# A change to a kernel

A Trainium2 kernel in raw Bass. Each change is traced through the code before it is run; then its result is given, and at the end why.

## The inputs

From the reference program:

~~~python
kernel_name = 'mk_seq_preln_d1_jaxref_r4_0ed402'
~~~

The reference program's inputs, by name, type and shape:

~~~text
L0_attn_x: float32 [4, 1024, 256]
L0_attn_Wq: float32 [256, 256]
L0_attn_bq: float32 [256]
L0_attn_Wk: float32 [256, 256]
L0_attn_bk: float32 [256]
L0_attn_Wv: float32 [256, 256]
L0_attn_bv: float32 [256]
L0_attn_Wo: float32 [256, 256]
L0_attn_bo: float32 [256]
L0_ffn_norm_weight: float32 [256]
L0_ffn_gate_weight: bfloat16 [8, 256]
L0_ffn_gate_bias: bfloat16 [8]
L0_ffn_mlp1_weight: bfloat16 [8, 512, 256]
L0_ffn_mlp1_bias: bfloat16 [8, 512]
L0_ffn_mlp2_weight: bfloat16 [8, 256, 256]
L0_ffn_mlp2_bias: bfloat16 [8, 256]
~~~

## The kernel

This version passes the check below. Parts that the changes do not touch are left out, as marked.

~~~python
from contextlib import ExitStack
import concourse.bass as bass
from concourse import mybir
FP32 = mybir.dt.float32
FP32R = mybir.dt.float32r
BF16 = mybir.dt.bfloat16
INT32 = mybir.dt.int32
ALU = mybir.AluOpType
ACT = mybir.ActivationFunctionType
AX_X = mybir.AxisListType.X
P = 128
B, L, E = 4, 1024, 256
H, HD = 16, 16
NE, TOPK, FI = 8, 2, 256
LIMIT, ALPHA, EPS = 7.0, 1.702, 1e-5
CT = E // P
TT = L // P
HG = 4
NG = H // HG
KT = L // P
STEPS = NG * KT
C = 512
NCH = L // C
TC = C // P
NF = 2 * NE
SROWS = 6 * HD
MROWS = 2
VW = HD + 1
SCALE = HD ** -0.5
SAFE_SCORE = 60.0
Q_PARTS = (0, 0, 0, 1, 1, 2)
K_PARTS = (0, 1, 2, 0, 1, 0)
def looped(value):
    return not isinstance(value, int)
def block_kernel(nc, x, wqk, bqk, wv, bv, wo, bo, nw, gate, gate_b, w1, b1, w2, b2, rope, ident_in, heads_in, rank_in,
                 out, safe_score=SAFE_SCORE):
    PREP = {}
    POST = {}
    EXPERTS = {}
    def place(table, step, half, *stages):
        table.setdefault((step, half), []).extend(stages)
    place(PREP, 0, 0, ("x_in", 0))
    place(PREP, 1, 0, ("stats1", 0))
    place(PREP, 1, 1, ("rstd1", 0))
    place(PREP, 2, 1, ("xn", 0))
    place(PREP, 3, 1, ("xT", 0))
    place(PREP, 4, 0, ("xT", 1))
    for a, t in enumerate((5, 8, 11, 15)):
        place(PREP, t, 0, ("qk", a))
        place(PREP, t, 1, ("rope", a))
        place(PREP, t + 2, 0, ("part1", a))
        place(PREP, t + 2, 1, ("length", a))
        place(PREP, t + 3, 0, ("part2", a))
        place(PREP, t + 3, 1, ("part3", a))
    place(PREP, 18, 0, ("v", 0))
    place(PREP, 21, 0, ("v", 1))
    place(PREP, 19, 1, ("guard", 0))
    place(POST, 0, 1, ("x1_in", 0))
    place(POST, 2, 0, ("x1_b", 0))
    place(POST, 6, 0, ("wo", 0))
    place(POST, 7, 0, ("wo", 1))
    place(POST, 8, 0, ("stats2", 0))
    place(POST, 8, 1, ("rstd2", 0))
    place(POST, 9, 1, ("xc", 0))
    place(POST, 10, 0, ("ss", 0))
    place(POST, 10, 1, ("ms", 0))
    place(POST, 11, 0, ("rrms", 0))
    place(POST, 11, 1, ("nf", 0))
    place(POST, 12, 0, ("nfT", 0))
    place(POST, 12, 1, ("logits", 0))
    place(POST, 13, 0, ("gates1", 0))
    place(POST, 13, 1, ("etop", 0))
    place(POST, 14, 0, ("gates2", 0))
    place(POST, 16, 0, ("combT", 0))
    place(POST, 16, 1, ("b2", 0))
    place(POST, 17, 0, ("b2", 1))
    FFN0, LAG = 13, 4
    for f in range(NF + LAG):
        step = FFN0 + f * 3 // 2
        if f >= LAG:
            place(EXPERTS, step, 0, ("down", f - LAG))
        if 1 <= f <= NF:
            place(EXPERTS, step, 0, ("tanh", f - 1))
            place(EXPERTS, step, 1, ("hidden", f - 1))
        if f < NF:
            place(EXPERTS, step, 1, ("up", f))
    FINAL = step
    place(EXPERTS, FINAL, 1, ("final", 0))
    FILLS = ("xT", "qk", "v", "length", "wo", "nfT", "logits", "combT", "b2")
    PREP_FILLS = sum(st in FILLS for l in PREP.values() for st, _ in l)
    POST_FILLS = sum(st in FILLS for l in POST.values() for st, _ in l)
    class Beside:
        def at(self, base, b, n, prep, post):
            self.n, self.last = base, None
            if looped(base) or base:
                for step in range(STEPS):
                    for half in range(2):
                        for _ in self.stages(b, n, step, half, prep, post, False):
                            pass
                self.n = base
        def stages(self, b, n, step, place, prep, post, late):
            todo = []
            after, before, before2 = (b + 1, n), ((b, n - 1) if n else (b - 1, NCH - 1)), (b - 1, n)
            if late:
                todo += [(st, a, before2) for st, a in EXPERTS.get((step + STEPS, place), [])]
            if prep:
                todo += [(st, a, after) for st, a in PREP.get((step, place), [])]
            if post:
                todo += [(st, a, before) for st, a in POST.get((step, place), [])]
                todo += [(st, a, before) for st, a in EXPERTS.get((step, place), [])]
            for st, a, (batch, chunk) in todo:
                k = (self.n, self.last)
                if st in FILLS:
                    self.n, self.last = self.n + 1, (st, a, NCH * batch + chunk)
                yield st, a, batch, chunk, k
    ctx = ExitStack()
    with ctx:
        def sb(name, shape, dt):
            return ctx.enter_context(nc.sbuf_tensor(name, shape, dt))
        def ps(name, shape, dt):
            return ctx.enter_context(nc.psum_tensor(name, shape, dt))
        def sem(name):
            return ctx.enter_context(nc.semaphore(name))
        def scratch(name, shape, dt):
            return nc.dram_tensor(name, shape, dt, kind="Internal").ap()
        qk_scr = scratch("qk_scr", (B, 2, 3, E, L), BF16)
        m_scr = scratch("m_scr", (B, MROWS, H, L), BF16)
        o_scr = scratch("o_scr", (B * NCH, NG, P, C), FP32)
        rec_scr = scratch("rec_scr", (B * NCH, NG, HG, C), FP32)
        wqk_sb = sb("wqk_sb", [P, CT, 2 * E], FP32)
        bqk_sb = sb("bqk_sb", [P, 4], FP32)
        wv_sb = sb("wv_sb", [P, CT, E], FP32)
        bv_sb = sb("bv_sb", [P, E], FP32)
# ... lines 134 to 150 left out
        X = sb("X", [P, TC, E], FP32)
        xn = sb("xn", [P, TC, E], FP32)
        xnT = sb("xnT", [P, CT, C], FP32)
        qb = sb("qb", [P, 2, C], FP32)
# ... lines 155 to 159 left out
        V = sb("V", [P, KT, H, VW], FP32)
# ... lines 161 to 163 left out
        O = sb("O", [P, 2, C], FP32)
# ... lines 165 to 170 left out
        X1s = sb("X1s", [P, 2, TC, E], FP32)
        xc = sb("xc", [P, 2, TC, E], BF16)
        nf = sb("nf", [P, TC, E], BF16)
        x2b = sb("x2b", [P, TC, E], BF16)
        nfT = sb("nfT", [P, CT, C], BF16)
        acc = sb("acc", [P, TC, E], FP32)
        combT = sb("combT", [NE, C], FP32)
        W1 = sb("W1", [P, 2, CT, 2 * FI], BF16)
        W2b = sb("W2b", [P, 2, CT * E], BF16)
# ... lines 180 to 187 left out
        mv1, mv2 = sb("mv1", [P, TC, 2], FP32), sb("mv2", [P, TC, 2], FP32)
        var1, rstd1, var2, rstd2, ss, ms, rrms, top1, top2, pickm, dtop, etop, w_1, w_2 = (
            sb(n, [P, TC], FP32) for n in ("var1", "rstd1", "var2", "rstd2", "ss", "ms", "rrms", "top1", "top2",
                                           "pickm", "dtop", "etop", "w_1", "w_2"))
        sqs = sb("sqs", [P, E], FP32)
        nsq = sb("nsq", [P, 2, 4], FP32)
# ... lines 194 to 200 left out
        S = ps("S", [P, 2, 2 * C], FP32)
        OP = ps("OP", [P, C], FP32)
        A = ps("A", [P, C], FP32)
        BB = ps("BB", [P, C], FP32)
        D = ps("D", [P, C], FP32)
        c_ld, c_set, passed = sem("c_ld"), sem("c_set"), sem("passed")
        d_full = sem("d_full")
# ... lines 208 to 211 left out
        scr_w = [sem("scr_w0"), sem("scr_w1")]
        nrm_red, nsq_s, nsqa_s, bound_s, flag_s = (sem(n) for n in ("nrm_red", "nsq_s", "nsqa_s", "bound_s", "flag_s"))
        vn_s, v_s = sem("vn_s"), sem("v_s")
        ex_ld = [sem("ex_ld0"), sem("ex_ld1")]
# ... lines 216 to 218 left out
        o_ev, o_w, o_r, sum_r, rec_s, rec_w, rec_r, on_s = (
            sem(n) for n in ("o_ev", "o_w", "o_r", "sum_r", "rec_s", "rec_w", "rec_r", "on_s"))
        x1_ld, x1_b, x1_s, stat2, aggr2, var2_s, rstd2_s, xc_s, ss_s, ms_s, rrms_s, nf_s, nfT_s = (
            sem(n) for n in ("x1_ld", "x1_b", "x1_s", "stat2", "aggr2", "var2_s", "rstd2_s", "xc_s", "ss_s", "ms_s",
                             "rrms_s", "nf_s", "nfT_s"))
        gating, dtop_s, etop_s, comb_s, combT_s, acc_s = (
# ... lines 225 to 229 left out
        N_LOADS = 16
        N_CONST_SET = 10
        STACK = 16 * (2 * len(Q_PARTS) + 1)
        EX_STACK = 16 * 2 * len(Q_PARTS)
        GATES1, GATING = 13, 18
        PAIRS = 2 * STEPS
        x_v = x.rearrange("b (n t p) c -> (b n) p t c", p=P, t=TC)
        out_v = out.rearrange("b (n t p) c -> (b n) p t c", p=P, t=TC)
        def wait_apart(engine, *waits):
            for signal, value in waits:
                engine.wait_ge(signal, value)
                engine.sem_inc(passed, 1)
        FILLED0 = NCH * PREP_FILLS
        FILLED1 = FILLED0 + NCH * PREP_FILLS + POST_FILLS
        LOOP_FILLS = NCH * (PREP_FILLS + POST_FILLS)
        FILLED3 = FILLED1 + 2 * LOOP_FILLS
        FILLED4 = FILLED3 + NCH * POST_FILLS
        def run(engine, beside, stage, attend, start, turn):
            beside.at(0, 0, 0, False, False)
            for n in range(NCH):
                for step in range(STEPS):
                    for place in range(2):
                        for now in beside.stages(-1, n, step, place, True, False, False):
                            stage(*now)
            start()
            turn(0)
            def body(b, prep, base):
                beside.at(base, b - 1, NCH - 1, True, looped(b) or b >= 1)
                for n in range(NCH):
                    w = NCH * b + n
                    for s in range(STEPS):
                        def aside(place):
                            for now in beside.stages(b, n, s, place, prep, looped(b) or w >= 1, looped(b) or w >= 2):
                                stage(*now)
                        attend(b, n, s, prep, aside)
                if prep:
                    turn(b + 1)
# ... lines 267 to 270 left out
            beside.at(FILLED4, B - 1, NCH - 1, False, True)
            for step in range(FINAL + 1):
                for place in range(2):
                    attend(B, 0, step, False, None, place)
                    left = (B, 0, step, place, False, True, True) if step < STEPS else (B, 1, step - STEPS, place, False, False, True)
                    for now in beside.stages(*left):
                        stage(*now)
        block = ctx.enter_context(nc.Block())
        @block.sync
        def _(sp):
            loads = (
                (wqk_sb[:, :, :], wqk.rearrange("(c p) n -> p c n", p=P)), (bqk_sb[:, :], bqk),
                (wv_sb[:, :, :], wv.rearrange("(c p) n -> p c n", p=P)), (bv_sb[:, :], bv[None, :].to_broadcast([P, E])),
                (wo_sb[:, :, :], wo.rearrange("(c p) n -> p c n", p=P)), (bo_sb[:, :], bo[None, :].to_broadcast([P, E])),
                (nw_sb[:, :], nw[None, :].to_broadcast([P, E])),
                (gate_sb[:, :, :], gate.rearrange("(c p) n -> p c n", p=P)),
                (gate_b_sb[:, :], gate_b[None, :].to_broadcast([P, NE])),
                (b1_sb[:, :, :, :], b1), (b2_sb[:, :], b2), (cos_sb[:, :], rope[0]), (sin_sb[:, :], rope[1]),
                (ident[:, :], ident_in), (rank[:, :], rank_in[None, :].to_broadcast([P, NE])), (same_head_f[:, :], heads_in),
            )
            assert len(loads) == N_LOADS
            def stack(b, n, g, signal, shifts):
                for blk, (qp, kp) in enumerate(zip(Q_PARTS, K_PARTS)):
                    rows, ch = slice(HD * blk, HD * (blk + 1)), slice(HG * HD * g, HG * HD * (g + 1))
                    sp.dma_start(Qs[rows, g % 2, :, :],
                                 qk_scr[b, 0, qp, ch, C * n:C * (n + 1)].rearrange("(j d) t -> d j t", d=HD)).then_inc(signal, 16)
                    sp.dma_start(Ks[rows, g % 2, :, :],
                                 qk_scr[b, 1, kp, ch, :].rearrange("(j d) t -> d j t", d=HD)).then_inc(signal, 16)
                if shifts:
                    sp.dma_start(Qs[SROWS:SROWS + MROWS, g % 2, :, :],
                                 m_scr[b, :, HG * g:HG * (g + 1), C * n:C * (n + 1)]).then_inc(signal, 16)
            def flag_of(b):
                return sp.value_load(exact_flag[0:1, bass.ds(b, 1)], min_val=0, max_val=1)
            def stage(st, a, bb, n, filling):
                k = filling[0]
                u = NCH * bb + n
                if st == "x_in":
                    if looped(u) or u >= 1:
                        sp.wait_ge(xn_s, TC * u)
                    sp.dma_start(X[:, :, :], x_v[bass.ds(u, 1)].rearrange("o p t c -> (o p) t c")).then_inc(x_ld, 16)
                elif st == "part3":
                    sp.wait_ge(qk_p3, 4 * u + a + 1)
                    sp.dma_start(qk_scr[bb, a // 2, :, P * (a % 2):P * (a % 2 + 1), C * n:C * (n + 1)]
                                 .rearrange("a p t -> p a t"), parts[:, a % 2, :, :]).then_inc(scr_w[a % 2], 16)
                elif st == "x1_in":
                    if looped(bb) or bb:
                        sp.wait_ge(acc_s, 2 * u)
                    sp.dma_start(X1s[:, n, :, :], x_v[bass.ds(u, 1)].rearrange("o p t c -> (o p) t c")).then_inc(x1_ld, 16)
                elif st == "up":
                    e, it = divmod(a, 2)
                    if it == 1 and e + 2 < NE:
                        wait_apart(sp, (m1_mm, 4 * NE * u + 4 * (e + 1)), (w2_s, NE * u + e + 1))
                        load_expert(e + 2)
                    if a == NF - 1:
                        wait_apart(sp, (m1_mm, 4 * NE * (u + 1)), (w2_s, NE * (u + 1)))
                        load_expert(0)
                        load_expert(1)
                elif st == "final":
                    sp.wait_ge(x2_s, 2 * (u + 1))
                    sp.dma_start(out_v[bass.ds(u, 1)].rearrange("o p t c -> (o p) t c"), acc[:, :, :]).then_inc(out_w, 16)
            def load_expert(e):
                sp.dma_start(W1[:, e % 2, :, :], w1[e]).then_inc(w1_ld[e % 2], 16)
                sp.dma_start(W2b[:, e % 2, :], w2[e]).then_inc(w2_ld[e % 2], 16)
            def output_way(b, n, g, kt, place):
                u = NCH * b + n
                G = NG * u + g
# ... lines 337 to 339 left out
                if (kt, place) == (1, 1):
                    wait_apart(sp, (o_w, 16 * (G + 1)))
                    for j in range(HG):
                        r = 32 * j + HD
                        sp.dma_start(sums_c[32 * j:32 * (j + 1), :],
                                     o_scr[bass.ds(u, 1), g, r:r + 1, :].rearrange("o h (j t) -> (o h j) t", t=16)).then_inc(sum_r, 16)
                    if g == 0 and (looped(u) or u >= 1):
                        wait_apart(sp, (x1_s, 2 * u))
                    for j in range(HG):
# ... lines 349 to 354 left out
                if (kt, place) == (4, 0):
                    wait_apart(sp, (rec_w, 16 * (G + 1)))
                    if g % 2 == 0 and (looped(u) or u >= 1 or g):
                        wait_apart(sp, (on_s, 2 * u + g // 2))
                    for j in range(HG):
# ... lines 360 to 363 left out
            def attend(b, n, s, prep, aside, place=None):
                g, kt = divmod(s, KT)
                for pl in range(2) if place is None else (place,):
                    if not (isinstance(b, int) and b == 0 and n == 0 and g == 0) and s < STEPS:
                        if g:
                            output_way(b, n, g - 1, kt, pl) if b is not B or g == 0 else None
# ... lines 370 to 373 left out
                    if aside is not None:
                        aside(pl)
                if aside is not None and kt == KT - 1:
                    done = 2 * KT * (NG * (NCH * b + n) + g + 1)
                    if g < 2 or n == 0:
# ... lines 379 to 384 left out
            def start():
                for slot in range(2):
                    load_expert(slot)
            def turn(b):
                wait_apart(sp, (scr_w[0], 64 * (b + 1)), (scr_w[1], 64 * (b + 1)), (flag_s, b + 1), (m_zero, 16 * B))
                with sp.If(flag_of(b) > 0):
                    if not (isinstance(b, int) and b == 0):
                        wait_apart(sp, (s_done, NCH * PAIRS * b))
                    for n in range(NCH):
# ... lines 394 to 420 left out
        def _(pe):
            mm = nc.tensor.matmul
            def read_of(st, a, u):
                return {"xT": (xnT_s, 2 * u + a + 1), "qk": (qk_b, 4 * u + a + 1), "length": (nrm_red, 4 * u + a + 1),
                        "v": (vn_s, 2 * u + a + 1), "wo": (x1_s, 2 * u + a + 1), "nfT": (nfT_s, u + 1),
                        "logits": (gating, GATING * u + 1), "combT": (combT_s, u + 1), "b2": (acc_s, 2 * u + a + 1)}[st]
            def stage(st, a, bb, n, filling):
# ... lines 428 to 436 left out
                elif st == "qk":
# ... lines 438 to 440 left out
                    last.then_inc(d_full, 1)
                elif st == "length":
                    pe.wait_ge(qk_sq, 4 * u + a + 1)
                    mm(D[:, :], same_head[:, :], sq[:, :], start=True, stop=True).then_inc(d_full, 1)
                elif st == "v":
# ... lines 446 to 449 left out
                    last.then_inc(d_full, 1)
                elif st == "wo":
                    pe.wait_ge(on_s, 2 * (u + 1))
                    for t in range(2):
# ... lines 454 to 457 left out
                    last.then_inc(d_full, 1)
                elif st == "nfT":
                    pe.wait_ge(nf_s, TC * (u + 1))
                    for c in range(CT):
                        for t in range(TC):
                            last = nc.tensor.transpose(D[:, :].bitcast(BF16)[:, C * c + P * t:C * c + P * (t + 1)],
                                                       nf[:, t, P * c:P * (c + 1)], identb[:, :])
                    last.then_inc(d_full, 1)
                elif st == "logits":
                    pe.wait_ge(nfT_s, u + 1)
                    for t in range(TC):
                        for c in range(CT):
                            last = mm(D[:, NE * t:NE * (t + 1)], nfT[:, c, P * t:P * (t + 1)], gate_sb[:, c, :],
                                      start=c == 0, stop=c == CT - 1)
                    last.then_inc(d_full, 1)
                elif st == "combT":
                    pe.wait_ge(comb_s, 3 * (u + 1))
                    for t in range(TC):
                        last = nc.tensor.transpose(D[0:NE, P * t:P * (t + 1)], comb[:, t, :], ident[:, :])
                    last.then_inc(d_full, 1)
                elif st == "b2":
                    pe.wait_ge(combT_s, u + 1)
                    for t in range(2):
                        tok = P * (2 * a + t)
                        last = mm(D[:, E * t:E * (t + 1)], combT[:, tok:tok + P], b2f[:, :], start=True, stop=True)
                    last.then_inc(d_full, 1)
                elif st == "up":
                    expert_up(a, u)
                elif st == "down":
                    expert_down(a, u)
            def expert_up(f, u):
                e, it = divmod(f, 2)
                if it == 0:
                    pe.wait_ge(w1_ld[e % 2], 16 * (4 * u + e // 2 + 1))
                if f == 0:
                    pe.wait_ge(nfT_s, u + 1)
                if f >= LAG:
                    pe.wait_ge(m2_ev, 2 * (NF * u + f - LAG + 1))
                elif f:
                    pe.wait_ge(g_s, NF * u + f)
                for gl, bank in ((0, A), (1, BB)):
                    if gl and f:
                        pe.wait_ge(l_s, NF * u + f)
                    for c in range(CT):
                        last = mm(bank[:, :], W1[:, e % 2, c, FI * gl + P * it:FI * gl + P * (it + 1)], nfT[:, c, :],
                                  start=c == 0, stop=c == CT - 1)
                    last.then_inc(m1_mm, 1)
            def expert_down(m, u):
                e, hh = divmod(m, 2)
                if hh == 0:
                    pe.wait_ge(lo_s, NF * u + m + 2)
                    pe.wait_ge(w2_s, NE * u + e + 1)
                if m + LAG <= NF:
                    pe.wait_ge(g_s, NF * u + m + LAG)
                else:
                    pe.wait_ge(m2_ev, 2 * (NF * u + m))
                for q in range(2):
                    tok = P * (2 * hh + q)
# ... lines 516 to 520 left out
            def scores(b, n, s, j2):
                g, kt = divmod(s, KT)
                u = NCH * b + n
                if j2 == 0 and kt == 0:
                    pe.wait_ge(st_ld[g % 2], STACK * (2 * u + g // 2 + 1))
                if s or n or looped(b) or b:
                    pe.wait_ge(exp_done, PAIRS * u + 2 * s + j2 - 1)
                for i in range(2):
                    j = 2 * j2 + i
                    last = mm(S[:, j2, C * i:C * (i + 1)], Ks[0:SROWS + MROWS, g % 2, j, P * kt:P * (kt + 1)],
                              Qs[0:SROWS + MROWS, g % 2, j, :], start=True, stop=True)
                last.then_inc(s_done, 1)
            def values(b, n, s):
                g, kt = divmod(s, KT)
                u = NCH * b + n
                pe.wait_ge(exp_done, PAIRS * u + 2 * (s + 1))
                if n == 0 and g == 0:
                    pe.wait_ge(v_s, KT * b + kt + 1)
                if kt == 0 and (g or n or looped(b) or b):
                    pe.wait_ge(o_ev, NG * u + g)
                for j in range(HG):
                    last = mm(OP[32 * j:32 * j + VW, :], V[:, kt, HG * g + j, :], probs[:, s % 2, C * j:C * (j + 1)],
                              start=kt == 0, stop=kt == KT - 1)
                last.then_inc(av_done, 1)
            def attend(b, n, s, prep, aside, place=None):
                if aside is None:
                    return
                after = (b, n, s + 1) if s + 1 < STEPS else (b, n + 1, 0) if n + 1 < NCH else None
                if after:
                    scores(*after, 0)
                aside(0)
                if after:
                    scores(*after, 1)
                values(b, n, s)
                aside(1)
            def turn(b):
                wait_apart(pe, (flag_s, b + 1))
                flag = pe.value_load(exact_flag[0:1, bass.ds(b, 1)], min_val=0, max_val=1)
                with pe.If(flag > 0):
                    if not (isinstance(b, int) and b == 0):
                        wait_apart(pe, (exp_done, NCH * PAIRS * b))
                    for n in range(NCH):
# ... lines 563 to 577 left out
                    wait_apart(pe, (m_set, 2 * (b + 1)))
                with pe.If(flag < 1):
                    pe.sem_inc(ex_mm, 128)
                    pe.sem_inc(ex_t, 1)
# ... lines 582 to 587 left out
        def _(act):
            def stage(st, a, bb, n, filling):
                k = filling[0]
                u = NCH * bb + n
                if st == "xT" and a == 0:
                    act.wait_ge(d_full, k + 1)
                    nc.scalar.copy(xnT[:, 0, :], D[:, :]).then_inc(xnT_s, 1)
                elif st == "qk":
                    act.wait_ge(d_full, k + 1)
                    if looped(u) or u or a >= 2:
                        act.wait_ge(qk_sw, 4 * u + a - 1)
                        act.wait_ge(qk_cos, 4 * u + a - 1)
                    nc.scalar.activation(qb[:, a % 2, :], D[:, :], ACT.Identity, bias=bqk_sb[:, a:a + 1]).then_inc(qk_b, 1)
                elif st == "part1":
                    act.wait_ge(qk_rot, 4 * u + a + 1)
                    if looped(u) or u or a >= 2:
                        act.wait_ge(scr_w[a % 2], 32 * u + 16 * (a // 2))
                    nc.scalar.copy(parts[:, a % 2, 0, :], rot[:, a % 2, :]).then_inc(qk_p1, 1)
                    if looped(u) or u or a:
                        act.wait_ge(nrm_red, 4 * u + a)
                    nc.scalar.activation(sq[:, :], rot[:, a % 2, :], ACT.Square).then_inc(qk_sq, 1)
                elif st == "part2":
                    act.wait_ge(qk_r1, 4 * u + a + 1)
                    nc.scalar.copy(parts[:, a % 2, 1, :], sw[:, a % 2, :]).then_inc(qk_p2, 1)
                elif st == "ss":
                    for t in range(TC):
                        act.wait_ge(xc_s, TC * u + t + 1)
                        if t:
                            act.wait_ge(ss_s, TC * u + t)
                        nc.scalar.activation(sqs[:, :], xc[:, n, t, :], ACT.Square, accum_out=ss[:, t:t + 1]).then_inc(ss_s, 1)
                elif st == "nfT":
                    act.wait_ge(d_full, k + 1)
                    nc.scalar.copy(nfT[:, :, :].rearrange("p c t -> p (c t)"), D[:, :].bitcast(BF16)).then_inc(nfT_s, 1)
                elif st == "etop":
                    act.wait_ge(dtop_s, u + 1)
                    nc.scalar.activation(etop[:, :], dtop[:, :], ACT.Exp).then_inc(etop_s, 1)
                elif st == "tanh":
                    act.wait_ge(g_s, NF * u + a + 1)
                    if looped(u) or u or a >= 2:
                        act.wait_ge(act_s, NF * u + a - 1)
                    nc.scalar.activation(th_sb[:, a % 2, :], g_sb[:, a % 2, :], ACT.Tanh, scale=ALPHA / 2).then_inc(th_s, 1)
            def exps(b, n, s, j2):
                u = NCH * b + n
                act.wait_ge(s_done, PAIRS * u + 2 * s + j2 + 1)
                if j2 == 0 and (s >= 2 or n or looped(b) or b):
                    act.wait_ge(av_done, STEPS * u + s - 1)
                nc.scalar.activation(probs[:, s % 2, 2 * C * j2:2 * C * (j2 + 1)], S[:, j2, :], ACT.Exp,
                                     scale=SCALE).then_inc(exp_done, 1)
            def attend(b, n, s, prep, aside, place=None):
                if aside is None:
                    return
                if n == 0 and s == 0:
                    exps(b, 0, 0, 0)
                    exps(b, 0, 0, 1)
# ... lines 642 to 651 left out
        def _(pool):
            tt = nc.gpsimd.tensor_tensor
            def stage(st, a, bb, n, filling):
                k = filling[0]
                u = NCH * bb + n
                if st == "rstd1":
                    pool.wait_ge(var1_s, u + 1)
                    tt(rstd1[:, :], var1[:, :], half_pow[:, :], ALU.pow).then_inc(rstd1_s, 1)
                elif st == "rope":
                    cols, q = slice(C * n, C * (n + 1)), a % 2
                    pool.wait_ge(qk_b, 4 * u + a + 1)
# ... lines 663 to 670 left out
                    tt(rot[:, q, :], rot[:, q, :], sw[:, q, :], ALU.add).then_inc(qk_rot, 1)
                elif st == "length":
                    pool.wait_ge(qk_p1, 4 * u + a + 1)
                    tt(sw[:, a % 2, :], rot[:, a % 2, :], parts[:, a % 2, 0, :], ALU.subtract).then_inc(qk_r1, 1)
                elif st == "guard" and n == NCH - 1:
                    wait_apart(pool, (nsq_s, bb + 1))
                    nc.gpsimd.partition_all_reduce(nsqa[:, :], nsq2[:, :], P, bass.bass_isa.ReduceOp.max).then_inc(nsqa_s, 1)
                elif st == "x1_b":
                    wait_apart(pool, (x1_ld, 16 * (u + 1)))
                    tt(X1s[:, n, :, :], X1s[:, n, :, :], bo_sb[:, None, :].to_broadcast([P, TC, E]), ALU.add).then_inc(x1_b, 1)
                elif st == "rstd2":
                    pool.wait_ge(var2_s, u + 1)
                    tt(rstd2[:, :], var2[:, :], half_pow[:, :], ALU.pow).then_inc(rstd2_s, 1)
                elif st == "rrms":
                    pool.wait_ge(ms_s, u + 1)
                    tt(rrms[:, :], ms[:, :], half_pow[:, :], ALU.pow).then_inc(rrms_s, 1)
                elif st == "hidden":
                    e, it = divmod(a, 2)
                    if it == 0:
                        wait_apart(pool, (w2_ld[e % 2], 16 * (4 * u + e // 2 + 1)))
                        if looped(u) or u or e >= 2:
                            wait_apart(pool, (m2_mm, NF * u + 2 * (e - 1)))
                        nc.gpsimd.tensor_scalar(W2[:, e % 2, :], W2b[:, e % 2, :], 1.0, 1.0, ALU.mult, ALU.mult).then_inc(w2_s, 1)
                    if looped(u) or u or e >= 2:
                        pool.wait_ge(m2_mm, NF * u + 2 * (e - 1))
                    pool.wait_ge(hi_s, NF * u + a + 1)
                    tt(act_lo[:, e % 2, it, :], act_sb[:, a % 2, :], act_hi[:, e % 2, it, :].bitcast(FP32),
                       ALU.subtract).then_inc(lo_s, 1)
            def attend(b, n, s, prep, aside, place=None):
                g, kt = divmod(s, KT)
                if kt == 5 and place in (None, 0) and g % 2 == 0 and s < STEPS \
                        and not (isinstance(b, int) and b == 0 and n == 0 and g == 0):
                    u, c = (NCH * b + n, 0) if g else (NCH * b + n - 1, 1)
                    if b is not B or g == 0:
                        pool.wait_ge(rec_r, 64 * (NG * u + 2 * (c + 1)))
                        pool.wait_ge(o_r, 64 * (NG * u + 2 * (c + 1)))
                        tt(Op[:, c, :], Op[:, c, :], rec_b[:, :], ALU.mult).then_inc(on_s, 1)
                if aside is not None:
                    aside(0)
                    aside(1)
            pool.wait_ge(c_ld, 16 * N_LOADS)
            pool.wait_ge(c_set, N_CONST_SET)
            run(pool, Beside(), stage, attend, lambda: None, lambda b: None)
        @block.vector
        def _(dve):
            v = nc.vector
            def norm_stats(src, st, mv, var, stat_s, aggr_s, var_s, u):
                for t in range(TC):
                    v.bn_stats(st[:, t, :], src[:, t, :]).then_inc(stat_s, 1)
                for t in range(TC):
                    wait_apart(dve, (stat_s, TC * u + t + 1))
                    v.bn_aggr(mv[:, t, :], st[:, t, :]).then_inc(aggr_s, 1)
                dve.wait_ge(aggr_s, TC * (u + 1))
                v.tensor_scalar(var[:, :], mv[:, :, 1], EPS, None, ALU.add).then_inc(var_s, 1)
            def stage(st, a, bb, n, filling):
                k = filling[0]
                u = NCH * bb + n
                if st == "stats1":
                    dve.wait_ge(x_ld, 16 * (u + 1))
                    norm_stats(X, st1, mv1, var1, stat1, aggr1, var1_s, u)
                elif st == "xn":
                    dve.wait_ge(rstd1_s, u + 1)
                    for t in range(TC):
                        v.tensor_scalar(xn[:, t, :], X[:, t, :], mv1[:, t, 0:1], rstd1[:, t:t + 1],
                                        ALU.subtract, ALU.mult).then_inc(xn_s, 1)
                elif st == "xT" and a == 1:
                    dve.wait_ge(d_full, k + 1)
                    v.tensor_copy(xnT[:, 1, :], D[:, :]).then_inc(xnT_s, 1)
                elif st == "rope":
                    wait_apart(dve, (qk_b, 4 * u + a + 1), *([(qk_p3, 4 * u + a - 1)] if looped(u) or u or a >= 2 else []))
                    v.stream_shuffle(sw[:, a % 2, :], qb[:, a % 2, :], [r ^ 1 for r in range(32)]).then_inc(qk_sw, 1)
                elif st == "part3":
                    dve.wait_ge(qk_p2, 4 * u + a + 1)
                    v.tensor_tensor(parts[:, a % 2, 2, :], sw[:, a % 2, :], parts[:, a % 2, 1, :], ALU.subtract).then_inc(qk_p3, 1)
                elif st == "length":
                    t, hf = divmod(a, 2)
                    dve.wait_ge(d_full, k + 1)
                    v.reduce_max(nsq[:, t, 2 * hf + n:2 * hf + n + 1], D[:, :], AX_X).then_inc(nrm_red, 1)
                elif st == "guard" and n == NCH - 1:
                    v.reduce_max(nsq2[:, :], nsq[:, :, :], AX_X).then_inc(nsq_s, 1)
                    dve.wait_ge(nsqa_s, bb + 1)
                    v.tensor_tensor(bound[:, :], nsqa[:, 0:1], nsqa[:, 1:2], ALU.mult).then_inc(bound_s, 1)
                    dve.wait_ge(bound_s, bb + 1)
                    v.tensor_scalar(exact_flag[:, bass.ds(bb, 1)], bound[:, :],
                                    (safe_score / SCALE) ** 2 / 1.05 if safe_score > 0 else -1.0, None, ALU.is_gt).then_inc(flag_s, 1)
                elif st == "v":
                    if n == 0 and a == 0 and (looped(bb) or bb):
                        dve.wait_ge(v_s, KT * bb)
                    dve.wait_ge(d_full, k + 1)
                    t = TC * n + 2 * a
                    v.tensor_tensor(Vn[:, t:t + 2, :, :], D[:, :].rearrange("p (t h d) -> p t h d", t=2, h=H),
                                    bv_sb[:, :].rearrange("p (h d) -> p h d", h=H)[:, None, :, :].to_broadcast([P, 2, H, HD]),
                                    ALU.add).then_inc(vn_s, 1)
                elif st == "wo":
                    dve.wait_ge(x1_b, u + 1)
                    dve.wait_ge(d_full, k + 1)
                    xh = X1s[:, n, 2 * a:2 * a + 2, :].rearrange("p t c -> p (t c)")
                    v.tensor_tensor(xh, D[:, :], xh, ALU.add).then_inc(x1_s, 1)
                elif st == "stats2":
                    dve.wait_ge(x1_s, 2 * (u + 1))
                    norm_stats(X1s[:, n], st2, mv2, var2, stat2, aggr2, var2_s, u)
                elif st == "xc":
                    dve.wait_ge(rstd2_s, u + 1)
                    for t in range(TC):
                        v.tensor_scalar(xc[:, n, t, :], X1s[:, n, t, :], mv2[:, t, 0:1], rstd2[:, t:t + 1],
                                        ALU.subtract, ALU.mult).then_inc(xc_s, 1)
                elif st == "ms":
                    dve.wait_ge(ss_s, TC * (u + 1))
                    v.tensor_scalar(ms[:, :], ss[:, :], 1.0 / E, EPS, ALU.mult, ALU.add).then_inc(ms_s, 1)
                elif st == "nf":
                    dve.wait_ge(rrms_s, u + 1)
                    for t in range(TC):
                        v.scalar_tensor_tensor(nf[:, t, :], xc[:, n, t, :], rrms[:, t:t + 1], nw_sb[:, :],
                                               ALU.mult, ALU.mult).then_inc(nf_s, 1)
                elif st == "logits":
                    dve.wait_ge(d_full, k + 1)
                    v.tensor_tensor(lgb[:, :, :], D[:, 0:TC * NE].rearrange("p (t e) -> p t e", e=NE),
                                    gate_b_sb[:, None, :].to_broadcast([P, TC, NE]), ALU.add).then_inc(gating, 1)
                elif st == "gates1":
                    gates1(u)
                elif st == "gates2":
                    gates2(u)
                elif st == "combT":
                    dve.wait_ge(d_full, k + 1)
                    v.tensor_copy(combT[:, :], D[0:NE, :]).then_inc(combT_s, 1)
                elif st == "b2":
                    dve.wait_ge(d_full, k + 1)
                    if looped(u) or u:
                        dve.wait_ge(out_w, 16 * u)
                    v.tensor_copy(acc[:, 2 * a:2 * a + 2, :].rearrange("p t c -> p (t c)"), D[:, :]).then_inc(acc_s, 1)
                elif st in ("up", "hidden", "down"):
                    expert(st, a, u)
                elif st == "final":
                    final(u, n)
            def chain(u, k):
                done = [k]
                def link(ins):
                    done[0] += 1
                    ins.then_inc(gating, 1)
                    dve.wait_ge(gating, GATING * u + done[0])
                    return done[0]
                return link
            def over_experts(x):
                return x[:, :, None].to_broadcast([P, TC, NE])
            def gates1(u):
                link = chain(u, 1)
                def first_of(onehot, logits, top):
                    link(v.reduce_max(top[:, :], logits, AX_X))
                    link(v.tensor_tensor(pick[:, :, :], logits, over_experts(top), ALU.is_equal))
                    link(v.tensor_tensor(pick[:, :, :], pick[:, :, :], rank[:, None, :].to_broadcast([P, TC, NE]), ALU.mult))
                    link(v.reduce_max(pickm[:, :], pick[:, :, :], AX_X))
                    return link(v.tensor_tensor(onehot[:, :, :], pick[:, :, :], over_experts(pickm), ALU.is_equal))
# ... lines 823 to 827 left out
                v.tensor_tensor(dtop[:, :], top2[:, :], top1[:, :], ALU.subtract).then_inc(dtop_s, 1)
            def gates2(u):
                link = chain(u, GATES1)
                dve.wait_ge(etop_s, u + 1)
                link(v.tensor_scalar(w_2[:, :], etop[:, :], 1.0, None, ALU.add))
                link(v.reciprocal(w_1[:, :], w_2[:, :]))
                link(v.tensor_tensor(w_2[:, :], w_1[:, :], etop[:, :], ALU.mult))
                link(v.tensor_tensor(oh1[:, :, :], oh1[:, :, :], over_experts(w_1), ALU.mult))
                assert link(v.tensor_tensor(oh2[:, :, :], oh2[:, :, :], over_experts(w_2), ALU.mult)) == GATING
                v.tensor_tensor(comb[:, :, :], oh1[:, :, :], oh2[:, :, :], ALU.add).then_inc(comb_s, 1)
                dve.wait_ge(comb_s, 3 * u + 1)
                v.tensor_scalar(combh[:, :, :], comb[:, :, :], 0.5, None, ALU.mult).then_inc(comb_s, 2)
            def expert(st, f, u):
                e, it = divmod(f, 2)
                q, n = f % 2, NF * u + f
                if st == "up":
                    dve.wait_ge(m1_mm, 2 * n + 1)
                    if looped(u) or u or f >= 2:
# ... lines 846 to 848 left out
                    v.tensor_scalar(l_sb[:, q, :], BB[:, :], b1f[:, e, 1, it:it + 1], 1.0 - LIMIT, ALU.add, ALU.max).then_inc(l_s, 1)
                if st == "down":
                    dve.wait_ge(m2_mm, n + 1)
                    if f == 0:
# ... lines 853 to 855 left out
                    for i in range(2):
                        t = 2 * it + i
                        v.scalar_tensor_tensor(acc[:, t, :], A[:, E * i:E * (i + 1)], combh[:, t, e:e + 1], acc[:, t, :],
                                               ALU.mult, ALU.add).then_inc(m2_ev, 1)
                if st == "hidden":
                    dve.wait_ge(th_s, n + 1)
                    v.scalar_tensor_tensor(th_sb[:, q, :], th_sb[:, q, :], 1.0, g_sb[:, q, :], ALU.add, ALU.mult).then_inc(t1_s, 1)
# ... lines 863 to 869 left out
                    if looped(u) or u or e >= 2:
                        dve.wait_ge(m2_mm, NF * u + 2 * (e - 1))
                    v.tensor_copy(act_hi[:, e % 2, it, :], act_sb[:, q, :]).then_inc(hi_s, 1)
            def final(u, n):
                accv, x1v = (t[:, :, :].rearrange("p t c -> p (t c)") for t in (acc, X1s[:, n]))
                cb, xcv = (t[:, :, :].rearrange("p t c -> p (t c)") for t in (x2b, xc[:, n]))
                dve.wait_ge(m2_ev, 2 * NF * (u + 1))
                v.tensor_copy(cb, accv).then_inc(cb_s, 1)
                dve.wait_ge(cb_s, u + 1)
                v.tensor_tensor(cb, cb, xcv, ALU.add).then_inc(fo_s, 1)
                dve.wait_ge(fo_s, u + 1)
                for hf in range(2):
                    r = slice(C * hf, C * (hf + 1))
                    v.tensor_tensor(accv[:, r], x1v[:, r], cb[:, r], ALU.add).then_inc(x2_s, 1)
            def move_v(b, kt):
                if looped(b) or b >= 0:
                    dve.wait_ge(av_done, NCH * STEPS * b + NCH * STEPS - KT + kt + 1)
                dve.wait_ge(vn_s, 4 * (b + 2))
                v.tensor_copy(V[:, kt, :, 0:HD], Vn[:, kt, :, :]).then_inc(v_s, 1)
            def attend(b, n, s, prep, aside, place=None):
                g, kt = divmod(s, KT)
                first = isinstance(b, int) and b == 0 and n == 0 and g == 0
                if b is not B or g == 0:
                    G = NG * (NCH * b + n) + g - 1
                    if kt == 0 and not first and place in (None, 0):
                        dve.wait_ge(av_done, KT * (G + 1))
                        if G if isinstance(G, int) else True:
                            if looped(G) or G >= 2:
                                dve.wait_ge(o_w, 16 * (G - 1))
                        v.tensor_copy(O[:, (g - 1) % 2, :], OP[:, :]).then_inc(o_ev, 1)
                    if kt == 3 and not first and place in (None, 0):
                        dve.wait_ge(sum_r, 64 * (G + 1))
                        v.reciprocal(rec_c[:, :], sums_c[:, :]).then_inc(rec_s, 1)
                if aside is not None:
                    if n == NCH - 1 and g == NG - 1 and kt and prep:
                        move_v(b, kt - 1)
                    aside(0)
                    aside(1)
            def turn(b):
                move_v(b - 1, KT - 1) if looped(b) or b else [move_v(-1, kt) for kt in range(KT)]
                wait_apart(dve, (flag_s, b + 1))
                flag = dve.value_load(exact_flag[0:1, bass.ds(b, 1)], min_val=0, max_val=1)
                with dve.If(flag > 0):
                    for i in range(128):
                        n, g, j, t = i // 64, i // 16 % NG, i // TC % HG, i % TC
# ... lines 915 to 917 left out
                    wait_apart(dve, (ex_t, b + 1))
                    if not (isinstance(b, int) and b == 0):
                        wait_apart(dve, (m_w, 16 * b))
                    v.tensor_scalar(Mt[:, 0, :], S[0:H, 0, :], -1.0, None, ALU.mult).then_inc(m_set, 1)
                    wait_apart(dve, (m_set, 2 * b + 1))
                    v.scalar_tensor_tensor(Mt[:, 1, :], S[0:H, 0, :], -1.0, Mt[:, 0, :], ALU.mult, ALU.subtract).then_inc(m_set, 1)
                with dve.If(flag < 1):
                    dve.sem_inc(m_set, 2)
                    dve.sem_inc(ex_red, 128)
# ... lines 927 to 939 left out
def layouts(np, d):
    f = lambda n: np.asarray(d[n])
    wq, wk, wv, wo = (f(f"L0_attn_W{n}") for n in "qkvo")
    w1 = f("L0_ffn_mlp1_weight").reshape(NE, CT, P, 2, CT, P)
    w2 = f("L0_ffn_mlp2_weight").reshape(NE, E, CT, P)
    b1 = f("L0_ffn_mlp1_bias").reshape(NE, CT, P, 2)
    return {
# ... lines 947 to 950 left out
        "bv": f("L0_attn_bv"),
        "wo": wo.T,
        "bo": f("L0_attn_bo"),
        "nw": f("L0_ffn_norm_weight"),
# ... lines 955 to 958 left out
        "w2": w2.transpose(0, 3, 2, 1),
        "b2": f("L0_ffn_mlp2_bias"),
    }
def constants(np):
    inv = (1.0 / np.float32(10000.0) ** (np.arange(0, HD, 2, dtype=np.float32) / np.float32(HD))).astype(np.float32)
    ang = (np.arange(L, dtype=np.float32)[:, None] * inv[None, :]).astype(np.float32)
    ang = np.tile(np.repeat(ang, 2, axis=1).T, (P // HD, 1))
    sign = np.where(np.arange(P) % 2 == 0, -1.0, 1.0).astype(np.float32)[:, None]
    head = np.arange(P) // HD
    return {
        "rope": np.stack([np.cos(ang), np.sin(ang) * sign]).astype(np.float32),
        "ident_in": np.eye(P, dtype=np.float32),
        "heads_in": (head[:, None] == head[None, :]).astype(np.float32),
        "rank_in": np.arange(NE, 0, -1).astype(np.float32),
    }
def kernel(**inputs):
# ... lines 975 to 979 left out
    for name, a in {**layouts(_np, inputs), **constants(_np)}.items():
        a = _np.ascontiguousarray(a)
        arrays[f"in_{name}"] = a
        args[name] = nc.dram_tensor(f"in_{name}", a.shape, mybir.dt.from_np(a.dtype), kind="ExternalInput").ap()
    args["out"] = nc.dram_tensor("out_0", (B, L, E), FP32, kind="ExternalOutput").ap()
# ... lines 985 to 988 left out
~~~

## The check

Each version is built for the chip and then run in the instruction-level simulator with its race detector on. The run must end, and the outputs must be finite and agree with the reference within bounds. A version can fail by a data race, a semaphore race, a deadlock, NaN or inf, wrong values, a read of memory that it has not written, or a refusal by the build. The simulator fills memory that was never written with NaN and refuses most reads of bytes that still belong to an earlier tile. The race detector takes semaphore waits and drains, with what follows from them, as order. Queue order serves between TensorE's matmuls and transposes, except in the row-tile case below; on another engine it does not order a compute instruction's write after an earlier compute instruction's read, whatever the distance. It also counts as data races, when nothing orders them, two engines on one PSUM bank and 32-partition quadrant, reads included; two matmuls from different row tiles of one tiling mode into one bank and quadrant; and two Pool instructions in which different Q7 cores both read or both write the same 16 partitions, the cores being counted from each operand's start partition. A wait on an engine's compute instruction covers its earlier compute instructions. Most reads of SBUF or PSUM bytes last written under another tensor's name are refused, padding included.

## Change 1, to the kernel above

~~~diff
--- before.py
+++ after.py
@@ -37,55 +37,56 @@
     PREP = {}
     POST = {}
     EXPERTS = {}
-    def place(table, step, half, *stages):
-        table.setdefault((step, half), []).extend(stages)
-    place(PREP, 0, 0, ("x_in", 0))
-    place(PREP, 1, 0, ("stats1", 0))
-    place(PREP, 1, 1, ("rstd1", 0))
-    place(PREP, 2, 1, ("xn", 0))
-    place(PREP, 3, 1, ("xT", 0))
-    place(PREP, 4, 0, ("xT", 1))
-    for a, t in enumerate((5, 8, 11, 15)):
-        place(PREP, t, 0, ("qk", a))
-        place(PREP, t, 1, ("rope", a))
-        place(PREP, t + 2, 0, ("part1", a))
-        place(PREP, t + 2, 1, ("length", a))
-        place(PREP, t + 3, 0, ("part2", a))
-        place(PREP, t + 3, 1, ("part3", a))
-    place(PREP, 18, 0, ("v", 0))
-    place(PREP, 21, 0, ("v", 1))
-    place(PREP, 19, 1, ("guard", 0))
-    place(POST, 0, 1, ("x1_in", 0))
-    place(POST, 2, 0, ("x1_b", 0))
-    place(POST, 6, 0, ("wo", 0))
-    place(POST, 7, 0, ("wo", 1))
-    place(POST, 8, 0, ("stats2", 0))
-    place(POST, 8, 1, ("rstd2", 0))
-    place(POST, 9, 1, ("xc", 0))
-    place(POST, 10, 0, ("ss", 0))
-    place(POST, 10, 1, ("ms", 0))
-    place(POST, 11, 0, ("rrms", 0))
-    place(POST, 11, 1, ("nf", 0))
-    place(POST, 12, 0, ("nfT", 0))
-    place(POST, 12, 1, ("logits", 0))
-    place(POST, 13, 0, ("gates1", 0))
-    place(POST, 13, 1, ("etop", 0))
-    place(POST, 14, 0, ("gates2", 0))
-    place(POST, 16, 0, ("combT", 0))
-    place(POST, 16, 1, ("b2", 0))
-    place(POST, 17, 0, ("b2", 1))
-    FFN0, LAG = 13, 4
+    def place(table, half, *stages):
+        table.setdefault(divmod(half, 2), []).extend(stages)
+    place(PREP, 0, ("x_in", 0))
+    place(PREP, 3, ("stats1", 0))
+    place(PREP, 4, ("rstd1", 0))
+    place(PREP, 6, ("xn", 0))
+    place(PREP, 7, ("xT", 0))
+    place(PREP, 8, ("xT", 1))
+    for a, h in enumerate((10, 16, 26, 35)):
+        place(PREP, h, ("qk", a))
+        place(PREP, h + 1, ("rope", a))
+        place(PREP, h + 4, ("part1", a))
+        place(PREP, h + 5, ("length", a))
+        place(PREP, h + 6, ("part2", a))
+        place(PREP, h + 7, ("part3", a))
+    place(PREP, 38, ("v", 0))
+    place(PREP, 44, ("v", 1))
+    place(PREP, 41, ("guard", 0))
+    place(PREP, 43, ("flag", 0))
+    place(POST, 1, ("x1_in", 0))
+    place(POST, 4, ("x1_b", 0))
+    place(POST, 12, ("wo", 0))
+    place(POST, 13, ("wo", 1))
+    place(POST, 15, ("stats2", 0))
+    place(POST, 16, ("rstd2", 0))
+    place(POST, 18, ("xc", 0))
+    place(POST, 19, ("ss", 0))
+    place(POST, 20, ("ms", 0))
+    place(POST, 21, ("rrms", 0))
+    place(POST, 22, ("nf", 0))
+    place(POST, 23, ("nfT", 0))
+    place(POST, 24, ("logits", 0))
+    place(POST, 25, ("gates1", 0))
+    place(POST, 26, ("etop", 0))
+    place(POST, 28, ("gates2", 0))
+    place(POST, 30, ("combT", 0))
+    place(POST, 32, ("b2", 0))
+    place(POST, 33, ("b2", 1))
+    FFN0, LAG = 27, 3
     for f in range(NF + LAG):
-        step = FFN0 + f * 3 // 2
+        h = FFN0 + 3 * f
+        if 1 <= f <= NF:
+            place(EXPERTS, h, ("hidden", f - 1))
         if f >= LAG:
-            place(EXPERTS, step, 0, ("down", f - LAG))
-        if 1 <= f <= NF:
-            place(EXPERTS, step, 0, ("tanh", f - 1))
-            place(EXPERTS, step, 1, ("hidden", f - 1))
+            place(EXPERTS, h, ("down", f - LAG))
         if f < NF:
-            place(EXPERTS, step, 1, ("up", f))
-    FINAL = step
-    place(EXPERTS, FINAL, 1, ("final", 0))
+            place(EXPERTS, h + 1, ("up", f))
+            place(EXPERTS, h + 2, ("tanh", f))
+    FINAL = (h + 1) // 2
+    place(EXPERTS, h + 1, ("final", 0))
     FILLS = ("xT", "qk", "v", "length", "wo", "nfT", "logits", "combT", "b2")
     PREP_FILLS = sum(st in FILLS for l in PREP.values() for st, _ in l)
     POST_FILLS = sum(st in FILLS for l in POST.values() for st, _ in l)
@@ -747,7 +748,9 @@
                     dve.wait_ge(d_full, k + 1)
                     v.reduce_max(nsq[:, t, 2 * hf + n:2 * hf + n + 1], D[:, :], AX_X).then_inc(nrm_red, 1)
                 elif st == "guard" and n == NCH - 1:
+                    dve.wait_ge(nrm_red, 4 * (u + 1))
                     v.reduce_max(nsq2[:, :], nsq[:, :, :], AX_X).then_inc(nsq_s, 1)
+                elif st == "flag" and n == NCH - 1:
                     dve.wait_ge(nsqa_s, bb + 1)
                     v.tensor_tensor(bound[:, :], nsqa[:, 0:1], nsqa[:, 1:2], ALU.mult).then_inc(bound_s, 1)
                     dve.wait_ge(bound_s, bb + 1)
~~~

### Trace

1. Hunks in order.
 - `place` now takes a half index h and keys on `divmod(half, 2)`.
 - PREP: stats1 3, rstd1 4, xn 6, xT 7/8, qk 10/16/26/35 with rope +1, part1 +4, length +5, part2 +6, part3 +7; v 38/44, guard 41, new stage flag 43.
 - POST: wo 12/13, stats2 15, rstd2 16, xc 18, ss 19, ms 20, rrms 21, nf 22, nfT 23, logits 24, gates1 25, etop 26, gates2 28, combT 30, b2 32/33.
 - EXPERTS: LAG goes from 4 to 3. At h = 27+3f come hidden(f-1) then down(f-3), at h+1 up(f), at h+2 tanh(f). Final sits at 82. Banks A and BB, acc, th_sb and g_sb are touched.
 - VectorE guard: a new wait on `nrm_red`, and the bound/flag work moves to stage "flag".

2. Table range. f runs 0..18, so the last h is 81 and final is at half 82, key (41,0). `FINAL = (81+1)//2` = 41, and the tail loop runs steps 0..41 with both places. For step 41 it asks `EXPERTS.get((9+32, 0))`, which exists. Within the loop, late halves 64..82 become halves 0..18 two chunks on. No stage is dropped.

3. Fill counts for bank D. No stage of FILLS is added or removed, so FILLED0..4 hold. Does `self.last` still match at a body start? `at` replays the table: with prep the last fill is v(1) at 44; without prep it is b2(1) at 33. Each engine replays the same order, late then prep then post, and no two fills share a half. The PE reader wait from `read_of` (printed; its use in stage is left out) names the proper count for each neighbour, for instance length(0)→qk(1) on `nrm_red` 4u+1, and combT→length(2) on `combT_s` u+1.

4. Bank A with LAG 3. PE order is down(f-3), up(f). down(m) with m<=13 waits `g_s` NF*u+m+3: for m=0 that is 3, and up(0..2) were issued at halves 28, 31, 34 before 36. For m=13, f=16, the value is 16, with up(15) issued at 73 before 75. For m=14 the wait is `m2_ev` 28, for m=15 it is 30, which the preceding downs give. up(3) waits `m2_ev` 2*(3-3+1)=2, the evacuation of down(0); up(15) waits 26, that of down(12). up(1) and up(2) use `g_s` 1 and 2. So every PE write to A follows the VectorE read of the previous contents, and BB follows `l_s`.

5. up(0) of the next chunk waits only on its weights' `w1_ld` and on `nfT_s`. Is VectorE's read of A in down(15) covered? That down is at half 17, nf at 22 on the same engine, PE waits `nf_s` for the nfT transposes, and ACT follows. A wait on an engine's compute instruction covers its earlier compute instructions, so it is covered.

6. hidden now precedes down on VectorE. Could hidden(f-1) need a PE down behind the VectorE down? Its wait is `m2_mm` NF*u+2*(e-1). For f-1=4, e=2, that is 2, meaning down(0) and down(1); PE issued down(1) at half 39 and hidden(4) is at 42. For f-1=15 it needs 12. down(m), m even, waits `lo_s` m+2, which is hidden(m+1)=hidden(f-2), one group earlier. No cycle results.

7. tanh(f) at h+2 waits `g_s` f+1 (VectorE up at h+1) and `act_s` f-1, that is hidden(f-2) at 24+3f. hidden(f) at 30+3f waits `th_s`. The g_sb slot wait in `up` is left out. The printed hidden(f-2) has already waited for tanh(f-2), and VectorE's relative order hidden(f-1), up(f) is the former one. The waits in lines 853-855 for acc are unseen also; the printed fact is that b2 is at 32/33 and down(0) at 36.

8. Expert loads. SP up(1) at half 31 waits `m1_mm` 4 and `w2_s` 1; Pool hidden(0) is at 30. SP up(15) at late half 9 waits for PE up(15) in that half and hidden(14) at half 8. Does PE or Pool need a later SP action by then? hidden(14) needs W2b of expert 7, loaded at up(11), half 61. VectorE step 3 needs `sum_r`, sent in SP (1,1), half 3. The cycle does not form. Pool's multiply at step 5 needs the SP (4,0) work at half 8, also earlier.

9. wo(0) at half 12 waits `on_s` 2*(u+1); Pool's multiply stands at half 10 before its asides. wo(1) at 13 follows. stats2 at 15 waits `x1_s` 2*(u+1).

10. Late final(u-1) and post xc(u) share half 18; final is first. final reads slot (u-1)%2 of X1s and xc, and xc(u) writes the other. The slot xc(u) overwrites was last read by final(u-2); b2(u-1) on VectorE waited `out_w` 16*(u-1), and that store was issued after `x2_s`. x1_in(u) waits `acc_s` 2u, carrying the same order to SP. b2(u) at 32 waits `out_w` 16u, with SP's final at 18.

11. combh is written by gates2 at 28 and last read by down(15) at late 17; final's `m2_ev` wait at 18 orders the write after that read. nfT(u) is written at 23, behind a `d_full` of transposes that PE issued after up(15) at late 9.

12. The rope chain overlaps as part2(0)/qk(1) at 16 and part3(0)/rope(1) at 17. ACT does part2(0) first, needing Pool length(0) at 15; VectorE does part3(0), then rope(1). Slots a%2 reuse: rope(2) at 27 waits `qk_p3` 4u+1, from 17. The single `sq` is guarded by `nrm_red` 4u+a before Square.

13. guard at 41, n=1: `nrm_red` 4*(u+1) = 8*(bb+1), met by length(3) at 40. The reduce increments `nsq_s`; Pool reduces at 41; VectorE waits `nsqa_s` bb+1 at 43. nsq and nsq2 are rewritten only in the next batch, after that wait. Pool's next nsqa write waits `nsq_s`, which follows the bound read through `bound_s`. `flag_s` arrives at 43, before turn.

14. V: v(1) moves to half 44, step 22. `move_v` waits `vn_s` 4*(b+2) from step 25 on. v(0) waits `v_s` KT*bb, satisfied by the previous turn. xnT's next overwrite follows a later `d_full`.

15. Weighing: no fault is found in printed lines. The riskiest new access is down(m) writing bank A one group earlier; `pe.wait_ge(g_s, NF * u + m + LAG)` and up's `m2_ev` wait, both scaled by LAG, close it. The residue is unseen lines in stage, expert and attend. The forecast is a pass.

Verdict before the run: it passes the check (chance of passing: 86 in 100).

### Result

The version passed the check.

## Why change 1 passed

A near version failed with a data race:

~~~text
RaceCondition: Single-core race (core 0)
READ(nsq) without proper synchronization with prior op WRITE(nsq) which is DVE instruction #63, but this READ is only synchronized with DVE instructions through #62.
Prior Instruction I-13123 : DVE TensorReduce wait:S[d_full]>=22 out=[dt.float32@nsq_set+7:[[8, 128], [1, 1]]] in=[dt.float32@D_set:[[512, 128], [1, 512]]] op=AluOpType.max axis=AxisListType.X  update:S[nrm_red]++1
Current Instruction I-13126 : DVE TensorReduce out=[dt.float32@nsq2_set:[[2, 128], [1, 2]]] in=[dt.float32@nsq_set:[[8, 128], [4, 2], [1, 4]]] op=AluOpType.max axis=AxisListType.X  update:S[nsq_s]++1
~~~

From that version to this one:

~~~diff
--- before.py
+++ after.py
@@ -53,7 +53,8 @@
         place(PREP, h + 6, ("part2", a))
         place(PREP, h + 7, ("part3", a))
-    place(PREP, 44, ("v", 0))
-    place(PREP, 50, ("v", 1))
-    place(PREP, 43, ("guard", 0))
+    place(PREP, 38, ("v", 0))
+    place(PREP, 44, ("v", 1))
+    place(PREP, 41, ("guard", 0))
+    place(PREP, 43, ("flag", 0))
     place(POST, 1, ("x1_in", 0))
     place(POST, 4, ("x1_b", 0))
@@ -748,5 +749,7 @@
                     v.reduce_max(nsq[:, t, 2 * hf + n:2 * hf + n + 1], D[:, :], AX_X).then_inc(nrm_red, 1)
                 elif st == "guard" and n == NCH - 1:
+                    dve.wait_ge(nrm_red, 4 * (u + 1))
                     v.reduce_max(nsq2[:, :], nsq[:, :, :], AX_X).then_inc(nsq_s, 1)
+                elif st == "flag" and n == NCH - 1:
                     dve.wait_ge(nsqa_s, bb + 1)
                     v.tensor_tensor(bound[:, :], nsqa[:, 0:1], nsqa[:, 1:2], ALU.mult).then_inc(bound_s, 1)
~~~

The easiest place to break is the same-engine read of `nsq`. In chunk 1, `length(3)` at half 40 writes column 3 of row t = 1, which is the message's `nsq_set+7`. One half later, "guard" reduces all of `nsq` on VectorE.

`dve.wait_ge(nrm_red, 4 * (u + 1))` keeps it right. At u = 1 the value is 8, and the eighth increment comes from that last `length`.

In the starting kernel the halves were `length(3)` 35, `v(0)` 36 and guard 39. `read_of` gives ("length", 3) the wait `nrm_red` 4u+4. TensorE very likely takes it before filling D for `v(0)` (the use in `stage` is left out), and VectorE then waits on that `d_full`. So the `v` stage ordered the read by chance.

The near version put `v(0)` at 44, after guard at 43, and had no wait. Its run names exactly this pair: the write after `S[d_full]>=22` (12 fills of chunk 0 plus 10), and a read synchronized only through #62. The new version has `v(0)` at 38, before the write, so only the explicit wait serves.

The rule is in the message. The Trainium skill's VectorE page agrees: the DRAIN does not make a same-engine read-after-write safe.

On a chip. No chip run of this version is shown, and a pass in the simulator leaves that open.

The trace in hindsight. The forecast was right. Step 13 decided it: `nrm_red` at 4*(u+1) = 8*(bb+1) is met by `length(3)` at half 40. It did not say why the wait is needed, namely that `v(0)` no longer stands between write and read, and step 15 named bank A as the riskiest place instead. Step 3 leaned on the left-out use of `read_of`, and step 7 on left-out slot waits in `expert`, `acc` among them. The simulator pass settles both doubts for the checker.

To carry over. When stages of a schedule are moved on one engine, list each same-engine read that followed its write with no wait of its own, and check whether a stage that left the gap carried the ordering wait.
